# A change to a kernel

A Trainium2 kernel in raw Bass. Each change is traced through the code before it is run; then its result is given, and at the end why.

## The inputs

From the reference program:

~~~python
kernel_name = 'mk_rec_standalone_d1_rec_r8_b161b8'
~~~

The reference program's inputs, by name, type and shape:

~~~text
r_goby_idx: int32 [2048]
r_is_indel: int32 [2048]
r_matches_ref: int32 [2048]
r_from_seq: int32 [2048, 64]
r_to_seq: int32 [2048, 64]
r_count_fwd: int32 [2048]
r_count_rev: int32 [2048]
r_nwf_numbers: int32 [11, 2048, 32]
r_nwf_freqs: int32 [11, 2048, 32]
L0_rec_goby_emb: float32 [100, 4]
L0_rec_bool_emb: float32 [2, 2]
L0_rec_count_emb: float32 [12500, 5]
L0_rec_base_emb: float32 [85, 6]
L0_rec_seq_Wx: float32 [6, 256]
L0_rec_seq_Wh: float32 [64, 256]
L0_rec_seq_b: float32 [256]
L0_rec_nwf_num_emb: float32 [6, 1000, 4]
L0_rec_nwf_freq_emb: float32 [6, 1000, 4]
L0_rec_nwf_Wx: float32 [6, 8, 32]
L0_rec_nwf_Wh: float32 [6, 8, 32]
L0_rec_nwf_b: float32 [6, 32]
L0_rec_reduce_W: float32 [234, 64]
L0_rec_reduce_b: float32 [64]
~~~

## The kernel

This version passes the check below. Parts that the changes do not touch are left out, as marked.

~~~python
from contextlib import ExitStack
from itertools import zip_longest
import numpy as np
import concourse.bass as bass
from concourse import mybir
F32 = mybir.dt.float32
BF16 = mybir.dt.bfloat16
I32 = mybir.dt.int32
I16 = mybir.dt.int16
U8 = mybir.dt.uint8
ALU = mybir.AluOpType
ACT = mybir.ActivationFunctionType
P = 128
B = 2048
SLOTS = B // P
LANES = P
SEQ_T, NWF_T = 64, 32
TOK_ROWS = 96
SEQ_H, SEQ_E, VOCAB = 64, 6, 85
NWF_H, NWF_E, NWF_ROWS = 8, 8, 1000
FEATURES = 11
COLS = FEATURES * LANES
SETS = [(0, 2), (2, 2), (4, 2), (6, 2), (8, 1), (9, 2)]
NSETS = len(SETS)
OUT = 64
CH = 512
CELLS = []
for _r in range(NWF_T):
# ... lines 29 to 32 left out
CELLS.append(("nwf", NWF_T - 1, 1))
NCELLS = len(CELLS)
NUMBER = {x: n for n, x in enumerate(CELLS)}
PARTS = [((0, 512, ((0, 0, 256), (1, 256, 256))), (512, 512, ((2, 0, 256), (3, 256, 256)))),
         ((1152, 256, ((5, 0, 256),)), (1024, 128, ((4, 0, 128),)))]
GATES = [(2, ACT.Tanh), (0, ACT.Sigmoid), (1, ACT.Sigmoid), (3, ACT.Sigmoid)]
FORGET = 2
PAIRS = []
for _m in (0, 4, 1, 2, 3, 5):
    if SETS[_m][1] == 2:
        PAIRS += [[(_ty, _m, (0, 1)), (_ty, _m, (2, 3))] for _ty in range(2)]
    else:
        PAIRS.append([(_ty, _m, (0, 1, 2, 3)) for _ty in range(2)])
NPAIRS = len(PAIRS)
ALL_PAIRS = NPAIRS * NWF_T
SET_LAST = [max(j for j, pair in enumerate(PAIRS) if pair[0][1] == m) for m in range(NSETS)]
SHARE = 2 * FEATURES * B // P
PAIRS_AT = [[] for _ in CELLS]
SETS_AT = [[] for _ in CELLS]
for _r in range(NWF_T):
    _j = NPAIRS * _r
    _share = [2, 2, 2, 3, 2] if _r == 0 else [2, 2, 1, 2, 2, 2]
    _first = NUMBER["seq", 2 * _r, 0]
    for _k, _n in enumerate(_share):
        PAIRS_AT[_first + _k] = list(range(_j, _j + _n))
        _j += _n
        SETS_AT[_first + _k + 1] += [(_r, m) for m in range(NSETS)
                                     if _j - _n <= NPAIRS * _r + SET_LAST[m] < _j]
FIRST_ROUNDS = 1
ROUND_AT = {(0, 3)[_r - 1] if _r < 3 else NUMBER["nwf", _r - 2, 0]: _r for _r in range(FIRST_ROUNDS, NWF_T)}
PACKED = (0, 1, 6)
ROUND_AWAY = 3.0 * 2 ** 30
AHEAD, X_RING = 2, 3
LOW_RING, HIGH_RING, HOT_RING, KEPT_RING = 4, 5, 2, 4
def later_seq(n):
    kind, step, k = CELLS[n]
    s = 2 * step + k + AHEAD
    return s if kind == "seq" and s < 2 * SEQ_T else None
LAST = NCELLS - 1
FIRST_NWF = NUMBER["nwf", 0, 0]
LAST_SEQ = NUMBER["seq", SEQ_T - 1, 1]
USES = [("sx", _s) for _s in range(AHEAD)]
for _n in range(NCELLS):
    _x = [("x", _r, _m) for _r, _m in SETS_AT[_n]]
    if CELLS[_n][0] == "seq":
        USES += [("gate", _n, 0), *_x, ("gate", _n, 1)]
        if later_seq(_n) is not None:
# ... lines 80 to 86 left out
USE = {x: n for n, x in enumerate(USES)}
LOW_BASE, LOW_BITS = 128.0, 0x4300
X_ROWS = 9 * SEQ_E
C_ID, C_RED, C_DIAG, C_LOW, C_HIGH, C_SEQ, C_XP, C_SLOT, C_QUARTER, C_LOWER, C_UPPER, C_ALL = 0, 128, 192, 256, 257, 258, 259, 262, 266, 270, 271, 272
def at_least(eng, sem, value):
    if value > 0:
        eng.wait_ge(sem, value)
def build(nc, few, tokens, indices, goby_emb, bool_emb, count_emb, tables, seq_x_w, seq_h_w, rows, bias, rest_rows,
          seq_rows, dense_rows, consts, out):
    ctx = ExitStack()
    with ctx:
        def sb(name, shape, dt, stack=ctx):
            return stack.enter_context(nc.sbuf_tensor(name, shape, dt))
        def sem(name):
            return ctx.enter_context(nc.semaphore(name))
        low_dram = nc.dram_tensor("low_digits", [NWF_T, NPAIRS, 4, 2, CH], BF16, kind="Internal").ap()
        high_dram = nc.dram_tensor("high_digits", [NWF_T, NPAIRS, 4, 2, CH], U8, kind="Internal").ap()
        byte_dram = nc.dram_tensor("low_bytes", [NWF_T, NPAIRS, 4 * CH * 2], U8, kind="Internal").ap()
        tok_dram = nc.dram_tensor("seq_tokens", [SEQ_T, SLOTS // 2, 2, 2, LANES], BF16, kind="Internal").ap()
        cst = sb("cst", [P, C_ALL], F32)
        seq_wh = sb("seq_wh", [P, 4, SEQ_H], F32)
        seq_wx = sb("seq_wx", [P, 4, SEQ_H], BF16)
        seq_out_w = sb("seq_out_w", [P, OUT], F32)
        nwf_w = sb("nwf_w", [P, 2, NSETS, 4, 64], F32)
        nwf_bias = sb("nwf_bias", [P, NSETS, 4], F32)
        tab = sb("tab", [P, 3, 2 * NSETS, 32], BF16)
        seq_tab = sb("seq_tab", [P, 64], BF16)
        rest_w = sb("rest_w", [P, OUT], F32)
        small_w = sb("small_w", [P, 4, OUT], F32)
        small_rows = sb("small_rows", [P, SLOTS, 32], F32)
        few_idx = sb("few_idx", [P, 5, SLOTS], I32)
        nwf_rows = sb("nwf_rows", [P, 2, NSETS * 4, 8], F32)
        def gather_small(pool, places):
            for n, s in places:
                table = (goby_emb, bool_emb, bool_emb, count_emb, count_emb)[n]
                at, width = ((0, 4), (4, 2), (6, 2), (8, 5), (13, 5))[n]
                nc.gpsimd.indirect_dma_start(
                    out=small_rows[:, s, at:at + width], out_offset=None, in_=table,
                    in_offset=bass.IndirectOffsetOnAxis(ap=few_idx[:, n, s:s + 1], axis=0)).then_inc(s_gather, 16)
        SMALL = [(n, s) for n in range(5) for s in range(SLOTS)]
        FIRST_GATHER = 12
        seq_h = sb("seq_h", [P, 2, 2, CH], F32)
        nwf_h = [sb(f"nwf_h{k}", [P, p[1] + q[1]], F32) for k, (p, q) in enumerate(PARTS)]
        nwf_hq = [sb(f"nwf_hq{k}", [P, q[1]], F32) for k, (p, q) in enumerate(PARTS)]
        seq_c = sb("seq_c", [P, 2, 2 * CH], F32)
        nwf_c = [sb(f"nwf_c{k}", [P, p[1] + q[1]], F32) for k, (p, q) in enumerate(PARTS)]
        nwf_x = sb("nwf_x", [P, 2, COLS], F32)
# ... lines 134 to 139 left out
        kept = sb("kept", [P, KEPT_RING, 2, CH], F32)
# ... lines 141 to 149 left out
        W = SEQ_T * 2 * B // P
# ... lines 151 to 155 left out
        NT, XB = 2 * NSETS + 1, 4 * SEQ_H
        room = [0]
        def part_of(words):
            room[0] += words
            return spare[:, room[0] - words:room[0]]
        def by_table(flat):
            return flat.rearrange("p (n d) -> p n d", n=NT)
# ... lines 163 to 175 left out
        dense_w = end[:, dense_at:dense_at + 4 * FEATURES * OUT].rearrange("p (f s o) -> p f s o", f=FEATURES, s=4)
        ab = [ctx.enter_context(nc.psum_tensor(f"ab{n}", [P, 2, CH], F32)) for n in range(2)]
        f_ps = ctx.enter_context(nc.psum_tensor("f_ps", [P, 2, CH], F32))
        e_ps = ctx.enter_context(nc.psum_tensor("e_ps", [P, 2, CH], F32))
# ... lines 180 to 199 left out
        ab_ready = sem("ab_ready")
        ab_done = sem("ab_done")
        f_ready = sem("f_ready")
        f_done = sem("f_done")
        low_here = [sem(f"low_here{n}") for n in range(LOW_RING)]
        high_here = [sem(f"high_here{n}") for n in range(HIGH_RING)]
        hot_ready = sem("hot_ready")
        looked_up = sem("looked_up")
        kept_ready = sem("kept_ready")
        ig_ready = sem("ig_ready")
        c_scaled = sem("c_scaled")
        c_ready = sem("c_ready")
        tanh_ready = sem("tanh_ready")
        h_ready = sem("h_ready")
        q_moved = [sem(f"q_moved{k}") for k in range(2)]
# ... lines 215 to 218 left out
        dense_step = sem("dense_step")
# ... lines 220 to 222 left out
        def widths(n):
            kind, _, k = CELLS[n]
            return (CH, CH) if kind == "seq" else (PARTS[k][0][1], PARTS[k][1][1])
        def flat(bank):
            return bank[:, :, :].rearrange("p b c -> p (b c)")
        def in_sbuf(n):
            return slice(0, sum(widths(n)))
        def in_psum(n):
            wp, wq = widths(n)
            return slice(CH - wp, CH + wq)
        def h_of(n):
            kind, _, k = CELLS[n]
            return seq_h[:, k, :, :].rearrange("p b c -> p (b c)") if kind == "seq" else nwf_h[k][:, :]
        def c_of(n):
            kind, _, k = CELLS[n]
            return seq_c[:, k, :] if kind == "seq" else nwf_c[k][:, :]
        def begin_use(pe, what):
            at_least(pe, ab_done, USE[what] - 1)
            return ab[USE[what] % 2]
        def ab_is_done(eng, what):
            at_least(eng, ab_done, USE[what] + 1)
        chain = [0]
        def link(dve, ins):
            chain[0] += 1
            ins.then_inc(s_chain, 1)
            dve.wait_ge(s_chain, chain[0])
        def in_range(dve, near, wrap, src, rows, to=None):
            link(dve, nc.vector.tensor_scalar(near, src, float(-rows), float(rows - 1), ALU.max, ALU.min))
            link(dve, nc.vector.tensor_scalar(wrap, near, 0.0, float(rows), ALU.is_lt, ALU.mult))
            return nc.vector.tensor_tensor(near if to is None else to, near, wrap, ALU.add)
        def make_few(dve):
            dve.wait_ge(s_few, 16)
            for a, b, rows in ((0, 1, 100), (1, 3, 2), (3, 5, 12500)):
                link(dve, in_range(dve, few_f[:, a:b, :], few_idx[:, a:b, :], few_in[:, a:b, :], rows))
            nc.vector.tensor_copy(few_idx[:, :, :], few_f[:, :, :]).then_inc(s_few_idx, 1)
        def make_tokens(dve):
            dve.wait_ge(s_tokens, 16)
            in_range(dve, tok_near, tok_wrap, tok_raw, VOCAB, tok_of).then_inc(tokens_made, 1)
        def load_raw(sp, r):
            at_least(sp, digits_made, r - 1)
            sp.dma_start(raw[:, r % 2, :], indices[:, r, :]).then_inc(raw_here[r % 2], 16)
# ... lines 264 to 272 left out
        def store_digits(sp, r):
            sp.wait_ge(digits_made, r + 1)
            for to, of in ((low_dram[r, :, :, :, :].rearrange("j g u c -> (j g u c)"), low_of),
                           (byte_dram[r, :, :].rearrange("j c -> (j c)"), bytes_of),
                           (high_dram[r, :, :, :, :].rearrange("j g u c -> (j g u c)"), high_of)):
                sp.dma_start(to.rearrange("(p c) -> p c", p=P), of[:, r % 2, :]).then_inc(digits_stored[r % 2], 16)
        def in_parts(dve, parts, left, rest):
            for part in range(3):
                link(dve, nc.vector.tensor_copy(parts(part), left))
                if part < 2:
                    link(dve, nc.vector.tensor_tensor(rest, left, parts(part), ALU.subtract))
                left, rest = rest, left
# ... lines 285 to 294 left out
        def make_tables(dve):
            dve.wait_ge(s_tables, 16)
            in_parts(dve, lambda part: tab_p[:, part, :, :], tab_f, tab_r)
            nc.vector.tensor_copy(tab[:, :, :, :], tab_p[:, :, 0:2 * NSETS, :])
            for j in range(3):
                nc.vector.tensor_copy(seq_tab[:, 3 * SEQ_E * j:3 * SEQ_E * (j + 1)].rearrange("p (i d) -> p i d", i=3),
                                      tab_p[:, :, 2 * NSETS, 0:SEQ_E])
            nc.vector.memset(seq_tab[:, X_ROWS:X_ROWS + 3], 1.0)
# ... lines 303 to 310 left out
        def seq_compare(dve, s):
            at_least(dve, tok_here[s % 2], 16 * (s // 2 + 1))
            if s >= 2:
                at_least(dve, ab_ready, USE["sx", s - 2] + 1)
            nc.vector.tensor_scalar(seq_hot[:, s % 2, :], tok[:, s % 2, :], cst[0:TOK_ROWS, C_SEQ:C_SEQ + 1], None,
                                    ALU.is_equal).then_inc(seq_hot_ready, 1)
        def seq_lookup(pe, s):
            at_least(pe, seq_hot_ready, s + 1)
            to = begin_use(pe, ("sx", s))
            view = seq_hot[:, s % 2, :].rearrange("p (q h z l) -> p q h z l", q=2, h=2, z=2)
            for q in range(2):
                for z in range(2):
                    for c in range(2):
                        last = nc.tensor.matmul(to[64 * z + 32 * c:64 * z + 32 * c + 32, q, :],
                                                seq_tab[0:TOK_ROWS, 32 * c:32 * c + 32], view[:, q, :, z, :],
                                                start=True, stop=True)
            last.then_inc(ab_ready, 1)
        def seq_store_x(act, s):
            act.wait_ge(ab_ready, USE["sx", s] + 1)
            nc.scalar.copy(seq_x[:, s % X_RING, :, :], ab[USE["sx", s] % 2][:, :, :]).then_inc(ab_done, 1)
        def words_of(p):
            return low[:, p % LOW_RING, 0, :]
# ... lines 333 to 364 left out
        def look_up(pe, p):
            at_least(pe, hot_ready, p + 1)
            at_least(pe, kept_ready, p)
            for i, (ty, m, _) in enumerate(PAIRS[p % NPAIRS]):
                for part in range(3):
                    for g in range(4):
                        last = nc.tensor.matmul(e_ps[32 * g:32 * g + 32, i, :], tab[:, part, 2 * m + ty, :],
                                                hot[:, p % HOT_RING, g, i, :],
                                                start=(part == 0), stop=(part == 2))
            last.then_inc(looked_up, 1)
        def keep_wanted(dve, p):
            at_least(dve, high_here[p % HIGH_RING], 4 * 16 * (p // HIGH_RING + 1))
            at_least(dve, looked_up, p + 1)
            if p >= KEPT_RING:
                r, j = divmod(p - KEPT_RING, NPAIRS)
                dve.wait_ge(ab_ready, USE["x", r, PAIRS[j][0][1]] + 1)
            wanted = high[:, p % HIGH_RING, :, :].rearrange("p u c -> p (u c)")
            wanted = wanted.rearrange("p (c u) -> p u c" if p % NPAIRS in PACKED else "p (u c) -> p u c", u=2)
            nc.vector.scalar_tensor_tensor(out=kept[:, p % KEPT_RING, :, :], in0=wanted,
                                           scalar=cst[:, C_HIGH:C_HIGH + 1], in1=e_ps[:, :, :],
                                           op0=ALU.is_equal, op1=ALU.mult).then_inc(kept_ready, 1)
        def set_input(pe, r, m):
            first, last_pair = SET_LAST[m] - (SETS[m][1] == 2), SET_LAST[m]
            at_least(pe, kept_ready, NPAIRS * r + last_pair + 1)
            to = begin_use(pe, ("x", r, m))
            n = SETS[m][1] * LANES
            units = [(ty, k, q, p, i) for p in range(first, last_pair + 1)
                     for i, (ty, _, quads) in enumerate(PAIRS[p]) for k, q in enumerate(quads)]
            for ty, k, q, p, i in units:
                last = nc.tensor.matmul(to[32 * q:32 * q + 32, 0, 0:n], cst[:, C_RED + 32 * ty:C_RED + 32 * ty + 32],
                                        kept[:, (NPAIRS * r + p) % KEPT_RING, i, k * n:(k + 1) * n],
                                        start=(ty == 0), stop=(ty == 1))
            last.then_inc(ab_ready, 1)
        def sum_sets(pe, n):
            for r, m in SETS_AT[n]:
                set_input(pe, r, m)
        def store_x(act, r, m):
            f, count = SETS[m]
            what = ("x", r, m)
            act.wait_ge(ab_ready, USE[what] + 1)
            nc.scalar.copy(nwf_x[:, r % 2, f * LANES:(f + count) * LANES],
                           ab[USE[what] % 2][:, 0, 0:count * LANES]).then_inc(ab_done, 1)
        def store_sets(act, n):
            for r, m in SETS_AT[n]:
                store_x(act, r, m)
        def gate(pe, n, g):
            kind, step, k = CELLS[n]
            place = GATES[g][0]
            h = h_of(n)
            wp = widths(n)[0]
            if g == 0:
                if kind == "seq":
                    ab_is_done(pe, ("sx", 2 * step + k))
                else:
                    ab_is_done(pe, ("x", step, 3 if k == 0 else 5))
                if step:
                    at_least(pe, h_ready, NUMBER[kind, step - 1, k] + 1)
                    if kind == "nwf":
                        pe.wait_ge(q_moved[k], 32 * step)
            if g == FORGET:
                at_least(pe, c_ready, n)
                bank = f_ps
            else:
                bank = begin_use(pe, ("gate", n, g))
            def tiles(lhs, rhs, spans, start, stop):
                for block, span in enumerate(spans):
                    if span is None:
                        continue
                    a, b = span
                    for half in range(2):
                        rows = slice(64 * half, 64 * half + 64)
                        to = 64 * (half ^ block)
                        cols = slice(CH - wp + a, CH - wp + b) if block == 0 else slice(CH + a, CH + b)
                        last = nc.tensor.matmul(flat(bank)[to:to + 64, cols], lhs(rows, half, block),
                                                rhs(rows, block, a, b), start=start, stop=stop)
                return last
            def h_rhs(rows, block, a, b):
                if kind == "nwf" and block:
                    return nwf_hq[k][rows, a:b]
                return h[rows, wp * block + a:wp * block + b]
            if kind == "seq":
                x = seq_x[:, (2 * step + k) % X_RING, :, :]
                every = ((0, CH), (0, CH))
                last = tiles(lambda rows, half, block: seq_wx[rows, place, :],
                             lambda rows, block, a, b: x[rows, block, a:b], every, True, not step)
                if step:
                    last = tiles(lambda rows, half, block: seq_wh[rows, place, :], h_rhs, every, False, True)
            else:
                x = nwf_x[:, step % 2, :]
                for sets in zip_longest(*(block[2] for block in PARTS[k])):
                    spans = [s and (s[1], s[1] + s[2]) for s in sets]
                    last = tiles(lambda rows, half, block: nwf_w[rows, 1 - half, sets[block][0], place, :],
                                 lambda rows, block, a, b: x[rows, PARTS[k][block][0] + a:PARTS[k][block][0] + b],
                                 spans, True, not step)
                    if step:
                        last = tiles(lambda rows, half, block: nwf_w[rows, half, sets[block][0], place, :],
                                     h_rhs, spans, False, True)
            last.then_inc(f_ready if g == FORGET else ab_ready, 1)
        def pieces(n, g):
            kind, _, k = CELLS[n]
            wp = widths(n)[0]
            if kind == "seq":
                return [(block, CH * block, CH, None) for block in range(2)]
            return [(block, wp * block + a, c, nwf_bias[:, m, GATES[g][0]:GATES[g][0] + 1])
                    for block in range(2) for m, a, c in PARTS[k][block][2]]
        def at_h(to, of, parts, function):
            for block, a, c, bias in parts:
                for half in range(2):
                    rows = slice(64 * half, 64 * half + 64) if block else slice(0, P)
                    there = slice(64 - 64 * half, 128 - 64 * half) if block else rows
                    if block or not half:
                        last = nc.scalar.activation(to[rows, a:a + c], of[there, a:a + c], function,
                                                    bias=0.0 if bias is None else bias[there, :])
            return last
        def in_place(to, of, n, g):
            if CELLS[n][0] == "seq":
                return nc.scalar.activation(to, of, GATES[g][1])
            for _, a, c, bias in pieces(n, g):
                last = nc.scalar.activation(to[:, a:a + c], of[:, a:a + c], GATES[g][1], bias=bias)
            return last
        def activate(act, n, g):
            what = ("gate", n, g)
            act.wait_ge(ab_ready, USE[what] + 1)
            at_least(act, h_ready if g == 3 else ig_ready, n - 1)
            to, of = gates[g][:, n % 2, in_sbuf(n)], flat(ab[USE[what] % 2])[:, in_psum(n)]
            if g == 3 and CELLS[n][0] == "seq":
                last = at_h(to, of, pieces(n, g), GATES[g][1])
            else:
                last = in_place(to, of, n, g)
            last.then_inc(ab_done, 1)
        def activate_f(act, n):
            act.wait_ge(f_ready, n + 1)
            f = flat(f_ps)[:, in_psum(n)]
            in_place(f, f, n, FORGET).then_inc(f_done, 1)
        def input_product(pool, n):
            cols = in_sbuf(n)
            ab_is_done(pool, ("gate", n, 1))
            at_least(pool, c_ready, n)
            nc.gpsimd.tensor_tensor(ig[:, cols], gates[0][:, n % 2, cols], gates[1][:, n % 2, cols],
                                    ALU.mult).then_inc(ig_ready, 1)
        def scale_c(dve, n):
            if n == 0:
                dve.wait_ge(state_set, 1)
            dve.wait_ge(f_done, n + 1)
            f = flat(f_ps)[:, in_psum(n)]
            nc.vector.tensor_tensor(f, c_of(n), f, ALU.mult).then_inc(c_scaled, 1)
        def add_c(dve, n):
            dve.wait_ge(c_scaled, n + 1)
            dve.wait_ge(ig_ready, n + 1)
            nc.vector.tensor_tensor(c_of(n), ig[:, in_sbuf(n)], flat(f_ps)[:, in_psum(n)],
                                    ALU.add).then_inc(c_ready, 1)
        def tanh_of(act, n):
            wp, wq = widths(n)
            at_least(act, c_ready, n + 1)
            at_least(act, h_ready, n)
            if CELLS[n][0] == "seq":
                last = at_h(tanh_c[:, in_sbuf(n)], c_of(n), [(0, 0, wp, None), (1, wp, wq, None)], ACT.Tanh)
            else:
                last = nc.scalar.activation(tanh_c[:, in_sbuf(n)], c_of(n), ACT.Tanh)
            last.then_inc(tanh_ready, 1)
        def new_h(pool, n):
            cols = in_sbuf(n)
            at_least(pool, tanh_ready, n + 1)
            ab_is_done(pool, ("gate", n, 3))
            kind, step, k = CELLS[n]
            if kind == "nwf" and step:
                pool.wait_ge(q_moved[k], 32 * step)
            nc.gpsimd.tensor_tensor(h_of(n), gates[3][:, n % 2, cols], tanh_c[:, cols],
                                    ALU.mult).then_inc(h_ready, 1)
        def place_nwf_w(act, z):
            for s in range(8):
                last = nc.scalar.activation(nwf_w[:, z, :, :, 8 * s:8 * s + 8].rearrange("p m g u -> p (m g) u"),
                                            nwf_rows[:, z, :, :], ACT.Copy, scale=cst[:, C_DIAG + 8 * s:C_DIAG + 8 * s + 1])
            last.then_inc(nwf_w_ready, 1)
        def move_q(sp, n):
            _, step, k = CELLS[n]
            wp, wq = widths(n)
            sp.wait_ge(h_ready, n + 1)
            for half in range(2):
                sp.dma_start(nwf_hq[k][64 * half:64 * half + 64, :], nwf_h[k][64 - 64 * half:128 - 64 * half, wp:wp + wq]
                             ).then_inc(q_moved[k], 16)
        def load_later(sp, p):
            if p < ALL_PAIRS:
                load_pair(sp, p)
        def place_dense_w(dve):
            dve.wait_ge(dense_here, 16)
            nc.vector.tensor_tensor(dense_w, dense_row[:, :, None, :].to_broadcast([P, FEATURES, 4, OUT]),
                                    cst[:, None, C_SLOT:C_SLOT + 4, None].to_broadcast([P, FEATURES, 4, OUT]),
                                    ALU.mult).then_inc(dense_ready, 1)
        def place_small_w(dve):
            dve.wait_ge(s_late, 32)
            nc.vector.tensor_tensor(small_w[:, :, :], rest_w[:, None, :].to_broadcast([P, 4, OUT]),
                                    cst[:, C_QUARTER:C_QUARTER + 4, None].to_broadcast([P, 4, OUT]),
                                    ALU.mult).then_inc(small_w_ready, 1)
        def sums_of(quad):
            bank = e_ps if quad < 2 else ab[USE["dense"] % 2]
            return bank[:, quad % 2, 0:4 * OUT]
        def dense_nwf(pe, k):
            pe.wait_ge(h_ready, NUMBER["nwf", NWF_T - 1, k] + 1)
            (pat, wp, _), (qat, wq, _) = PARTS[k]
            for block, at, w, a in ((0, pat, wp, 0), (1, qat, wq, wp)):
                pe.wait_ge(dense_step, 2 * k + block + 1)
                for j in range(w // LANES):
                    for r in range(4):
                        rows = slice(32 * r, 32 * r + 32)
                        last = nc.tensor.matmul(sums_of(r ^ (2 * block)), nwf_h[k][rows, a + j * LANES:a + (j + 1) * LANES],
                                                dense_w[rows, at // LANES + j, :, :].rearrange("p s o -> p (s o)"),
                                                start=False, stop=(k == 1 and block == 1 and j == w // LANES - 1),
                                                skip_group_check=True)
                last.then_inc(dense_step, 1)
        with nc.Block() as block:
            @block.sync
# ... lines 577 to 616 left out
            def _(dve):
# ... lines 618 to 650 left out
                        place_dense_w(dve)
                    scale_c(dve, n)
                add_c(dve, LAST)
                dve.wait_ge(dense_step, 5)
                for z in range(2):
                    nc.vector.tensor_scalar(y[:, 8 * z:8 * z + 8, :].rearrange("b (q s) o -> b q (s o)", q=2),
                                            (e_ps, ab[USE["dense"] % 2])[z][:, :, 0:4 * OUT],
                                            0.0, None, ALU.max).then_inc(y_ready, 1)
            @block.gpsimd
            def _(pool):
# ... lines 661 to 684 left out
            def _(act):
# ... lines 686 to 695 left out
                for n in range(NCELLS):
                    is_seq = CELLS[n][0] == "seq"
                    if n == LAST:
                        tanh_of(act, n - 1)
                    if not is_seq:
                        store_sets(act, n)
                    activate(act, n, 0)
                    if is_seq:
                        if n:
                            tanh_of(act, n - 1)
                        store_sets(act, n)
                    activate(act, n, 1)
                    if not is_seq and n < LAST:
                        tanh_of(act, n - 1)
# ... lines 710 to 713 left out
                    if n == LAST_SEQ + 1:
                        act.wait_ge(ab_ready, USE[("small",)] + 1)
                        act.wait_ge(hot_ready, ALL_PAIRS)
                        nc.scalar.copy(small, ab[USE[("small",)] % 2][:, 0, :]).then_inc(ab_done, 1)
                tanh_of(act, LAST)
            @block.tensor
            def _(pe):
# ... lines 721 to 723 left out
                for n in range(NCELLS):
                    if n == NUMBER["nwf", 0, 0]:
                        pe.wait_ge(nwf_w_ready, 2)
                    pairs = PAIRS_AT[n]
                    if CELLS[n][0] == "seq":
                        gate(pe, n, 0)
                        for p in pairs[:1]:
                            look_up(pe, p)
                        sum_sets(pe, n)
                    else:
                        sum_sets(pe, n)
                        for p in pairs[:1]:
                            look_up(pe, p)
                        gate(pe, n, 0)
                    gate(pe, n, 1)
                    for p in pairs[1:]:
                        look_up(pe, p)
                    if later_seq(n) is not None:
                        seq_lookup(pe, later_seq(n))
                    gate(pe, n, FORGET)
                    gate(pe, n, 3)
                    if n == LAST_SEQ + 1:
                        pe.wait_ge(s_gather, 16 * len(SMALL))
                        to = begin_use(pe, ("small",))
                        rows = small_rows[:, :, :].rearrange("b s d -> b (s d)")
                        for q in range(4):
                            last = nc.tensor.transpose(to[:, 0, q * LANES:(q + 1) * LANES], rows[:, q * P:(q + 1) * P],
                                                       cst[:, C_ID:C_ID + P])
                        last.then_inc(ab_ready, 1)
                pe.wait_ge(s_late, 32)
                pe.wait_ge(h_ready, LAST_SEQ + 1)
# ... lines 755 to 762 left out
                for q in range(4):
                    last = nc.tensor.matmul(sums_of(q), small[:, q * LANES:(q + 1) * LANES],
                                            small_w[:, :, :].rearrange("p s o -> p (s o)"),
                                            start=False, stop=False, skip_group_check=True)
                last.then_inc(dense_step, 1)
                pe.wait_ge(dense_ready, 1)
                for k in range(2):
                    dense_nwf(pe, k)
def constants():
    c = np.zeros((P, C_ALL), np.float32)
    c[:, C_ID:C_ID + P] = np.eye(P, dtype=np.float32)
    p = np.arange(P)
    quarter, high, dim = p // 32, (p % 32) // 4, p % 4
    for ty in range(2):
        c[p, C_RED + 32 * ty + 8 * quarter + 4 * ty + dim] = 1.0
    c[:, C_DIAG:C_DIAG + 64] = (p[:, None] % 64) // 8 == np.arange(64)[None, :] // 8
    c[:, C_LOW] = LOW_BASE + p
    c[:, C_LOWER] = p
    c[:, C_UPPER] = ROUND_AWAY + 256 * p
    c[:, C_HIGH] = high
    c[:, C_SEQ] = np.where(p < VOCAB, p, -1)
    c[:, C_QUARTER:C_QUARTER + 4] = p[:, None] // 32 == np.arange(4)[None, :]
    c[:, C_SLOT:C_SLOT + 4] = (p[:, None] % 32) // 8 == np.arange(4)[None, :]
    row = p % 64
    for j in range(3):
        c[:, C_XP + j] = (row // (3 * SEQ_E) == j) * (row < X_ROWS) + (row == X_ROWS + j)
    return c
def laid_out(f):
# ... lines 791 to 795 left out
    for j, pair in enumerate(PAIRS):
        for u, (ty, m, quads) in enumerate(pair):
# ... lines 798 to 803 left out
    for ty, k in enumerate(("L0_rec_nwf_num_emb", "L0_rec_nwf_freq_emb")):
# ... lines 805 to 810 left out
    seq_x_w[:, :X_ROWS, :] = np.tile(f["L0_rec_seq_Wx"], (9, 1))
    seq_x_w[:, X_ROWS:X_ROWS + 3, :] = f["L0_rec_seq_b"]
    seq_h_w = np.tile(f["L0_rec_seq_Wh"], (2, 1)).reshape(P, 4, SEQ_H)
    by_row = [np.tile(f[k].transpose(1, 0, 2).reshape(NWF_H, NSETS * 4, 8), (8, 1, 1))
              for k in ("L0_rec_nwf_Wh", "L0_rec_nwf_Wx")]
    rows = np.stack([np.concatenate(by_row), np.concatenate(by_row[::-1])], axis=1)
    bias = np.tile(f["L0_rec_nwf_b"].reshape(NSETS, 4, NWF_H).transpose(2, 0, 1), (SLOTS, 1, 1))
    w, b = f["L0_rec_reduce_W"], f["L0_rec_reduce_b"]
    rest_rows = np.zeros((4, 32, OUT), np.float32)
    rest_rows[:, :19] = np.concatenate([w[0:8], w[136:146], b[None, :]])
    dense_rows = np.tile(w[146:234].reshape(FEATURES, NWF_H, OUT).transpose(1, 0, 2), (SLOTS, 1, 1))
# ... lines 822 to 824 left out
_NAMES = ["few", "tokens", "indices", "goby_emb", "bool_emb", "count_emb", "tables", "seq_x_w", "seq_h_w", "rows",
          "bias", "rest_rows", "seq_rows", "dense_rows", "consts"]
def kernel(**inputs):
# ... lines 828 to 831 left out
    for name, a in zip(_NAMES, laid_out({k: np.asarray(v) for k, v in inputs.items()})):
        a = np.ascontiguousarray(a)
        arrays[f"in_{name}"] = a
        args.append(nc.dram_tensor(f"in_{name}", a.shape, mybir.dt.from_np(a.dtype), kind="ExternalInput").ap())
    args.append(nc.dram_tensor("out_y", (B, OUT), F32, kind="ExternalOutput").ap())
# ... lines 837 to 840 left out
~~~

## The check

Each version is built for the chip and then run in the instruction-level simulator with its race detector on. The run must end, and the outputs must be finite and agree with the reference within bounds. A version can fail by a data race, a semaphore race, a deadlock, NaN or inf, wrong values, a read of memory that it has not written, or a refusal by the build. The simulator fills memory that was never written with NaN and refuses most reads of bytes that still belong to an earlier tile.

## Change 1, to the kernel above

~~~diff
--- before.py
+++ after.py
@@ -1,5 +1,4 @@
 from contextlib import ExitStack
-from itertools import zip_longest
 import numpy as np
 import concourse.bass as bass
 from concourse import mybir
@@ -33,22 +32,23 @@
 CELLS.append(("nwf", NWF_T - 1, 1))
 NCELLS = len(CELLS)
 NUMBER = {x: n for n, x in enumerate(CELLS)}
-PARTS = [((0, 512, ((0, 0, 256), (1, 256, 256))), (512, 512, ((2, 0, 256), (3, 256, 256)))),
-         ((1152, 256, ((5, 0, 256),)), (1024, 128, ((4, 0, 128),)))]
+PARTS = [((0, 512, 0), (512, 512, 1)), ((1152, 256, 3), (1024, 128, 2))]
+X_TO, H_TO = (1, 3), (0, 2)
 GATES = [(2, ACT.Tanh), (0, ACT.Sigmoid), (1, ACT.Sigmoid), (3, ACT.Sigmoid)]
 FORGET = 2
 PAIRS = []
-for _m in (0, 4, 1, 2, 3, 5):
+for _m in (0, 1, 4, 2, 3, 5):
     if SETS[_m][1] == 2:
         PAIRS += [[(_ty, _m, (0, 1)), (_ty, _m, (2, 3))] for _ty in range(2)]
     else:
         PAIRS.append([(_ty, _m, (0, 1, 2, 3)) for _ty in range(2)])
 NPAIRS = len(PAIRS)
 ALL_PAIRS = NPAIRS * NWF_T
-SET_LAST = [max(j for j, pair in enumerate(PAIRS) if pair[0][1] == m) for m in range(NSETS)]
+SUMS = [((0, 1), 0, 512), ((4,), 1024, 128), ((2, 3), 512, 512), ((5,), 1152, 256)]
+SUM_PAIRS = [[j for j, pair in enumerate(PAIRS) if pair[0][1] in s[0]] for s in SUMS]
 SHARE = 2 * FEATURES * B // P
 PAIRS_AT = [[] for _ in CELLS]
-SETS_AT = [[] for _ in CELLS]
+SUMS_AT = [[] for _ in CELLS]
 for _r in range(NWF_T):
     _j = NPAIRS * _r
     _share = [2, 2, 2, 3, 2] if _r == 0 else [2, 2, 1, 2, 2, 2]
@@ -56,14 +56,14 @@
     for _k, _n in enumerate(_share):
         PAIRS_AT[_first + _k] = list(range(_j, _j + _n))
         _j += _n
-        SETS_AT[_first + _k + 1] += [(_r, m) for m in range(NSETS)
-                                     if _j - _n <= NPAIRS * _r + SET_LAST[m] < _j]
+        SUMS_AT[_first + _k + 1] += [(_r, i) for i, pairs in enumerate(SUM_PAIRS)
+                                     if _j - _n <= NPAIRS * _r + pairs[-1] < _j]
 FIRST_ROUNDS = 1
 ROUND_AT = {(0, 3)[_r - 1] if _r < 3 else NUMBER["nwf", _r - 2, 0]: _r for _r in range(FIRST_ROUNDS, NWF_T)}
 PACKED = (0, 1, 6)
 ROUND_AWAY = 3.0 * 2 ** 30
 AHEAD, X_RING = 2, 3
-LOW_RING, HIGH_RING, HOT_RING, KEPT_RING = 4, 5, 2, 4
+LOW_RING, HIGH_RING, HOT_RING, KEPT_RING = 4, 5, 2, 5
 def later_seq(n):
     kind, step, k = CELLS[n]
     s = 2 * step + k + AHEAD
@@ -73,7 +73,7 @@
 LAST_SEQ = NUMBER["seq", SEQ_T - 1, 1]
 USES = [("sx", _s) for _s in range(AHEAD)]
 for _n in range(NCELLS):
-    _x = [("x", _r, _m) for _r, _m in SETS_AT[_n]]
+    _x = [("x", _r, _i) for _r, _i in SUMS_AT[_n]]
     if CELLS[_n][0] == "seq":
         USES += [("gate", _n, 0), *_x, ("gate", _n, 1)]
         if later_seq(_n) is not None:
@@ -107,15 +107,16 @@
         seq_wh = sb("seq_wh", [P, 4, SEQ_H], F32)
         seq_wx = sb("seq_wx", [P, 4, SEQ_H], BF16)
         seq_out_w = sb("seq_out_w", [P, OUT], F32)
-        nwf_w = sb("nwf_w", [P, 2, NSETS, 4, 64], F32)
-        nwf_bias = sb("nwf_bias", [P, NSETS, 4], F32)
+        large_w = sb("large_w", [P, 2, 2, 4, 32], F32)
+        small_cell_w = sb("small_cell_w", [P, 2, 2, 4, 64], F32)
+        nwf_bias = sb("nwf_bias", [P, 4, 4], F32)
         tab = sb("tab", [P, 3, 2 * NSETS, 32], BF16)
         seq_tab = sb("seq_tab", [P, 64], BF16)
         rest_w = sb("rest_w", [P, OUT], F32)
         small_w = sb("small_w", [P, 4, OUT], F32)
         small_rows = sb("small_rows", [P, SLOTS, 32], F32)
         few_idx = sb("few_idx", [P, 5, SLOTS], I32)
-        nwf_rows = sb("nwf_rows", [P, 2, NSETS * 4, 8], F32)
+        nwf_rows = sb("nwf_rows", [P, 2, 4, 4, 8], F32)
         def gather_small(pool, places):
             for n, s in places:
                 table = (goby_emb, bool_emb, bool_emb, count_emb, count_emb)[n]
@@ -201,6 +202,8 @@
         ab_done = sem("ab_done")
         f_ready = sem("f_ready")
         f_done = sem("f_done")
+        x_part = [sem(f"x_part{b}") for b in range(2)]
+        h_part = [sem(f"h_part{b}") for b in range(2)]
         low_here = [sem(f"low_here{n}") for n in range(LOW_RING)]
         high_here = [sem(f"high_here{n}") for n in range(HIGH_RING)]
         hot_ready = sem("hot_ready")
@@ -377,55 +380,105 @@
             at_least(dve, looked_up, p + 1)
             if p >= KEPT_RING:
                 r, j = divmod(p - KEPT_RING, NPAIRS)
-                dve.wait_ge(ab_ready, USE["x", r, PAIRS[j][0][1]] + 1)
+                dve.wait_ge(ab_ready, USE["x", r, [j in pairs for pairs in SUM_PAIRS].index(True)] + 1)
             wanted = high[:, p % HIGH_RING, :, :].rearrange("p u c -> p (u c)")
             wanted = wanted.rearrange("p (c u) -> p u c" if p % NPAIRS in PACKED else "p (u c) -> p u c", u=2)
             nc.vector.scalar_tensor_tensor(out=kept[:, p % KEPT_RING, :, :], in0=wanted,
                                            scalar=cst[:, C_HIGH:C_HIGH + 1], in1=e_ps[:, :, :],
                                            op0=ALU.is_equal, op1=ALU.mult).then_inc(kept_ready, 1)
-        def set_input(pe, r, m):
-            first, last_pair = SET_LAST[m] - (SETS[m][1] == 2), SET_LAST[m]
-            at_least(pe, kept_ready, NPAIRS * r + last_pair + 1)
-            to = begin_use(pe, ("x", r, m))
-            n = SETS[m][1] * LANES
-            units = [(ty, k, q, p, i) for p in range(first, last_pair + 1)
-                     for i, (ty, _, quads) in enumerate(PAIRS[p]) for k, q in enumerate(quads)]
-            for ty, k, q, p, i in units:
-                last = nc.tensor.matmul(to[32 * q:32 * q + 32, 0, 0:n], cst[:, C_RED + 32 * ty:C_RED + 32 * ty + 32],
-                                        kept[:, (NPAIRS * r + p) % KEPT_RING, i, k * n:(k + 1) * n],
-                                        start=(ty == 0), stop=(ty == 1))
+        def sum_up(pe, r, i):
+            sets, _, cols = SUMS[i]
+            at_least(pe, kept_ready, NPAIRS * r + SUM_PAIRS[i][-1] + 1)
+            to = begin_use(pe, ("x", r, i))
+            units = [(ty, m, quads, p, u) for p in SUM_PAIRS[i] for u, (ty, m, quads) in enumerate(PAIRS[p])]
+            for ty, m, quads, p, u in sorted(units):
+                of = kept[:, (NPAIRS * r + p) % KEPT_RING, u, :]
+                if len(sets) == 2:
+                    places = [(2 * sets.index(m) + quads[0] // 2, 0)]
+                else:
+                    places = [(q, k * cols) for k, q in enumerate(quads)]
+                for group, a in places:
+                    last = nc.tensor.matmul(to[32 * group:32 * group + 32, 0, 0:cols],
+                                            cst[:, C_RED + 32 * ty:C_RED + 32 * ty + 32], of[:, a:a + cols],
+                                            start=(ty == 0), stop=(ty == 1))
             last.then_inc(ab_ready, 1)
-        def sum_sets(pe, n):
-            for r, m in SETS_AT[n]:
-                set_input(pe, r, m)
-        def store_x(act, r, m):
-            f, count = SETS[m]
-            what = ("x", r, m)
+        def sums(pe, n):
+            for r, i in SUMS_AT[n]:
+                sum_up(pe, r, i)
+        def store_x(act, r, i):
+            _, at, cols = SUMS[i]
+            what = ("x", r, i)
             act.wait_ge(ab_ready, USE[what] + 1)
-            nc.scalar.copy(nwf_x[:, r % 2, f * LANES:(f + count) * LANES],
-                           ab[USE[what] % 2][:, 0, 0:count * LANES]).then_inc(ab_done, 1)
-        def store_sets(act, n):
-            for r, m in SETS_AT[n]:
-                store_x(act, r, m)
+            nc.scalar.copy(nwf_x[:, r % 2, at:at + cols], ab[USE[what] % 2][:, 0, 0:cols]).then_inc(ab_done, 1)
+        def store_sums(act, n):
+            for r, i in SUMS_AT[n]:
+                store_x(act, r, i)
+        def inputs_here(pe, n):
+            kind, step, k = CELLS[n]
+            if kind == "seq":
+                ab_is_done(pe, ("sx", 2 * step + k))
+            else:
+                ab_is_done(pe, ("x", step, 2 if k == 0 else 3))
+            if step:
+                at_least(pe, h_ready, NUMBER[kind, step - 1, k] + 1)
+                if kind == "nwf":
+                    pe.wait_ge(q_moved[k], 32 * step)
+        def begin_gate(pe, n, g):
+            if g == FORGET:
+                at_least(pe, c_ready, n)
+                return f_ps
+            return begin_use(pe, ("gate", n, g))
+        def gates_of_large(pe, n, first, second):
+            step = CELLS[n][1]
+            if first == 0:
+                inputs_here(pe, n)
+            banks = {first: begin_gate(pe, n, first)}
+            def x_part_of(block, g, start):
+                for r in range(4):
+                    to = 32 * (r ^ X_TO[block])
+                    last = nc.tensor.matmul(banks[g][to:to + 32, block, :],
+                                            large_w[32 * r:32 * r + 32, 1, block, GATES[g][0], :],
+                                            nwf_x[32 * r:32 * r + 32, step % 2, CH * block:CH * block + CH],
+                                            start=start, stop=(not start or not step))
+                return last
+            def h_part_of(block, g, start):
+                h = nwf_hq[0] if block else nwf_h[0][:, 0:CH]
+                for r in range(4):
+                    to = 32 * (r ^ H_TO[block])
+                    last = nc.tensor.matmul(banks[g][to:to + 32, block, :],
+                                            large_w[32 * r:32 * r + 32, 0, block, GATES[g][0], :],
+                                            h[32 * r:32 * r + 32, :], start=start, stop=not start)
+                return last
+            done = {g: f_ready if g == FORGET else ab_ready for g in (first, second)}
+            if not step:
+                banks[second] = begin_gate(pe, n, second)
+                for g in (first, second):
+                    x_part_of(0, g, True)
+                    x_part_of(1, g, True).then_inc(done[g], 1)
+                return
+            turn = 2 * (step - 1) + (first != 0) + 1
+            for block in range(2):
+                x_part_of(block, first, True).then_inc(x_part[block], 1)
+                if block == 0:
+                    banks[second] = begin_gate(pe, n, second)
+                h_part_of(block, second, True).then_inc(h_part[block], 1)
+            for block in range(2):
+                pe.wait_ge(x_part[block], turn)
+                last = h_part_of(block, first, False)
+                if block:
+                    last.then_inc(done[first], 1)
+                pe.wait_ge(h_part[block], turn)
+                last = x_part_of(block, second, False)
+                if block:
+                    last.then_inc(done[second], 1)
         def gate(pe, n, g):
             kind, step, k = CELLS[n]
             place = GATES[g][0]
             h = h_of(n)
             wp = widths(n)[0]
             if g == 0:
-                if kind == "seq":
-                    ab_is_done(pe, ("sx", 2 * step + k))
-                else:
-                    ab_is_done(pe, ("x", step, 3 if k == 0 else 5))
-                if step:
-                    at_least(pe, h_ready, NUMBER[kind, step - 1, k] + 1)
-                    if kind == "nwf":
-                        pe.wait_ge(q_moved[k], 32 * step)
-            if g == FORGET:
-                at_least(pe, c_ready, n)
-                bank = f_ps
-            else:
-                bank = begin_use(pe, ("gate", n, g))
+                inputs_here(pe, n)
+            bank = begin_gate(pe, n, g)
             def tiles(lhs, rhs, spans, start, stop):
                 for block, span in enumerate(spans):
                     if span is None:
@@ -451,22 +504,21 @@
                     last = tiles(lambda rows, half, block: seq_wh[rows, place, :], h_rhs, every, False, True)
             else:
                 x = nwf_x[:, step % 2, :]
-                for sets in zip_longest(*(block[2] for block in PARTS[k])):
-                    spans = [s and (s[1], s[1] + s[2]) for s in sets]
-                    last = tiles(lambda rows, half, block: nwf_w[rows, 1 - half, sets[block][0], place, :],
-                                 lambda rows, block, a, b: x[rows, PARTS[k][block][0] + a:PARTS[k][block][0] + b],
-                                 spans, True, not step)
-                    if step:
-                        last = tiles(lambda rows, half, block: nwf_w[rows, half, sets[block][0], place, :],
-                                     h_rhs, spans, False, True)
+                spans = [(0, c) for _, c, _ in PARTS[k]]
+                last = tiles(lambda rows, half, block: small_cell_w[rows, 1 - half, 1 - block, place, :],
+                             lambda rows, block, a, b: x[rows, PARTS[k][block][0] + a:PARTS[k][block][0] + b],
+                             spans, True, not step)
+                if step:
+                    last = tiles(lambda rows, half, block: small_cell_w[rows, half, 1 - block, place, :],
+                                 h_rhs, spans, False, True)
             last.then_inc(f_ready if g == FORGET else ab_ready, 1)
         def pieces(n, g):
             kind, _, k = CELLS[n]
             wp = widths(n)[0]
             if kind == "seq":
                 return [(block, CH * block, CH, None) for block in range(2)]
-            return [(block, wp * block + a, c, nwf_bias[:, m, GATES[g][0]:GATES[g][0] + 1])
-                    for block in range(2) for m, a, c in PARTS[k][block][2]]
+            return [(block, wp * block, c, nwf_bias[:, place, GATES[g][0]:GATES[g][0] + 1])
+                    for block, (_, c, place) in enumerate(PARTS[k])]
         def at_h(to, of, parts, function):
             for block, a, c, bias in parts:
                 for half in range(2):
@@ -533,8 +585,13 @@
                                     ALU.mult).then_inc(h_ready, 1)
         def place_nwf_w(act, z):
             for s in range(8):
-                last = nc.scalar.activation(nwf_w[:, z, :, :, 8 * s:8 * s + 8].rearrange("p m g u -> p (m g) u"),
-                                            nwf_rows[:, z, :, :], ACT.Copy, scale=cst[:, C_DIAG + 8 * s:C_DIAG + 8 * s + 1])
+                nc.scalar.activation(small_cell_w[:, z, :, :, 8 * s:8 * s + 8].rearrange("p m g u -> p (m g) u"),
+                                     nwf_rows[:, z, 2:4, :, :].rearrange("p m g u -> p (m g) u"), ACT.Copy,
+                                     scale=cst[:, C_DIAG + 8 * s:C_DIAG + 8 * s + 1])
+            for s in range(4):
+                last = nc.scalar.activation(large_w[:, z, :, :, 8 * s:8 * s + 8].rearrange("p m g u -> p (m g) u"),
+                                            nwf_rows[:, z, 0:2, :, :].rearrange("p m g u -> p (m g) u"), ACT.Copy,
+                                            scale=cst[:, C_SLOT + s:C_SLOT + s + 1])
             last.then_inc(nwf_w_ready, 1)
         def move_q(sp, n):
             _, step, k = CELLS[n]
@@ -559,17 +616,31 @@
         def sums_of(quad):
             bank = e_ps if quad < 2 else ab[USE["dense"] % 2]
             return bank[:, quad % 2, 0:4 * OUT]
-        def dense_nwf(pe, k):
-            pe.wait_ge(h_ready, NUMBER["nwf", NWF_T - 1, k] + 1)
-            (pat, wp, _), (qat, wq, _) = PARTS[k]
+        def dense_large(pe):
+            pe.wait_ge(h_ready, NUMBER["nwf", NWF_T - 1, 0] + 1)
+            for block in range(2):
+                for turn in range(2):
+                    pe.wait_ge(dense_step, 2 * block + turn + 1)
+                    for f in range(2):
+                        for r in range(4):
+                            group = r ^ X_TO[block]
+                            m, k = 2 * block + group // 2, turn ^ (group // 2)
+                            at = CH * block + (2 * k + f) * LANES
+                            last = nc.tensor.matmul(sums_of(2 * (group % 2) + k), nwf_h[0][32 * r:32 * r + 32, at:at + LANES],
+                                                    dense_w[32 * r:32 * r + 32, 2 * m + f, :, :].rearrange("p s o -> p (s o)"),
+                                                    start=False, stop=False, skip_group_check=True)
+                    last.then_inc(dense_step, 1)
+        def dense_small(pe):
+            pe.wait_ge(h_ready, NUMBER["nwf", NWF_T - 1, 1] + 1)
+            (pat, wp, _), (qat, wq, _) = PARTS[1]
             for block, at, w, a in ((0, pat, wp, 0), (1, qat, wq, wp)):
-                pe.wait_ge(dense_step, 2 * k + block + 1)
+                pe.wait_ge(dense_step, 4 + block + 1)
                 for j in range(w // LANES):
                     for r in range(4):
                         rows = slice(32 * r, 32 * r + 32)
-                        last = nc.tensor.matmul(sums_of(r ^ (2 * block)), nwf_h[k][rows, a + j * LANES:a + (j + 1) * LANES],
+                        last = nc.tensor.matmul(sums_of(r ^ (2 * block)), nwf_h[1][rows, a + j * LANES:a + (j + 1) * LANES],
                                                 dense_w[rows, at // LANES + j, :, :].rearrange("p s o -> p (s o)"),
-                                                start=False, stop=(k == 1 and block == 1 and j == w // LANES - 1),
+                                                start=False, stop=(block == 1 and j == w // LANES - 1),
                                                 skip_group_check=True)
                 last.then_inc(dense_step, 1)
         with nc.Block() as block:
@@ -651,7 +722,7 @@
                         place_dense_w(dve)
                     scale_c(dve, n)
                 add_c(dve, LAST)
-                dve.wait_ge(dense_step, 5)
+                dve.wait_ge(dense_step, 7)
                 for z in range(2):
                     nc.vector.tensor_scalar(y[:, 8 * z:8 * z + 8, :].rearrange("b (q s) o -> b q (s o)", q=2),
                                             (e_ps, ab[USE["dense"] % 2])[z][:, :, 0:4 * OUT],
@@ -698,12 +769,12 @@
                     if n == LAST:
                         tanh_of(act, n - 1)
                     if not is_seq:
-                        store_sets(act, n)
+                        store_sums(act, n)
                     activate(act, n, 0)
                     if is_seq:
                         if n:
                             tanh_of(act, n - 1)
-                        store_sets(act, n)
+                        store_sums(act, n)
                     activate(act, n, 1)
                     if not is_seq and n < LAST:
                         tanh_of(act, n - 1)
@@ -725,13 +796,22 @@
                     if n == NUMBER["nwf", 0, 0]:
                         pe.wait_ge(nwf_w_ready, 2)
                     pairs = PAIRS_AT[n]
+                    if CELLS[n][0] == "nwf" and CELLS[n][2] == 0:
+                        sums(pe, n)
+                        for p in pairs[:1]:
+                            look_up(pe, p)
+                        gates_of_large(pe, n, 0, 1)
+                        for p in pairs[1:]:
+                            look_up(pe, p)
+                        gates_of_large(pe, n, FORGET, 3)
+                        continue
                     if CELLS[n][0] == "seq":
                         gate(pe, n, 0)
                         for p in pairs[:1]:
                             look_up(pe, p)
-                        sum_sets(pe, n)
+                        sums(pe, n)
                     else:
-                        sum_sets(pe, n)
+                        sums(pe, n)
                         for p in pairs[:1]:
                             look_up(pe, p)
                         gate(pe, n, 0)
@@ -766,8 +846,8 @@
                                             start=False, stop=False, skip_group_check=True)
                 last.then_inc(dense_step, 1)
                 pe.wait_ge(dense_ready, 1)
-                for k in range(2):
-                    dense_nwf(pe, k)
+                dense_large(pe)
+                dense_small(pe)
 def constants():
     c = np.zeros((P, C_ALL), np.float32)
     c[:, C_ID:C_ID + P] = np.eye(P, dtype=np.float32)
@@ -811,10 +891,13 @@
     seq_x_w[:, :X_ROWS, :] = np.tile(f["L0_rec_seq_Wx"], (9, 1))
     seq_x_w[:, X_ROWS:X_ROWS + 3, :] = f["L0_rec_seq_b"]
     seq_h_w = np.tile(f["L0_rec_seq_Wh"], (2, 1)).reshape(P, 4, SEQ_H)
-    by_row = [np.tile(f[k].transpose(1, 0, 2).reshape(NWF_H, NSETS * 4, 8), (8, 1, 1))
-              for k in ("L0_rec_nwf_Wh", "L0_rec_nwf_Wx")]
-    rows = np.stack([np.concatenate(by_row), np.concatenate(by_row[::-1])], axis=1)
-    bias = np.tile(f["L0_rec_nwf_b"].reshape(NSETS, 4, NWF_H).transpose(2, 0, 1), (SLOTS, 1, 1))
+    of_h, of_x = [np.tile(f[k].transpose(1, 0, 2).reshape(NWF_H, NSETS, 4, 8), (8, 1, 1, 1))
+                  for k in ("L0_rec_nwf_Wh", "L0_rec_nwf_Wx")]
+    rows = np.stack([np.stack([np.concatenate([k[:, 0:4:2], k[:, 4:6]], axis=1) for k in (of_h, of_x)], axis=1),
+                     np.stack([np.concatenate([j[:, 1:4:2], k[:, 4:6]], axis=1)
+                               for j, k in ((of_h, of_x), (of_x, of_h))], axis=1)]).reshape(P, 2, 4, 4, 8)
+    bias_of = np.tile(f["L0_rec_nwf_b"].reshape(NSETS, 4, NWF_H).transpose(2, 0, 1), (8, 1, 1))
+    bias = np.concatenate([bias_of[:, [0, 3, 4, 5]], bias_of[:, [1, 2, 4, 5]]])
     w, b = f["L0_rec_reduce_W"], f["L0_rec_reduce_b"]
     rest_rows = np.zeros((4, 32, OUT), np.float32)
     rest_rows[:, :19] = np.concatenate([w[0:8], w[136:146], b[None, :]])
~~~

### Trace

1. Hunks in order.
 - `zip_longest` import removed.
 - `PARTS` becomes (column, width, bias place); `X_TO`, `H_TO` are new; set order becomes (0,1,4,2,3,5).
 - `SUMS`, `SUM_PAIRS`, `SUMS_AT` replace `SET_LAST`, `SETS_AT`; `KEPT_RING` goes 4 to 5; `USES` keys follow.
 - `nwf_w` splits into `large_w`, `small_cell_w`; `nwf_bias` and `nwf_rows` shrink.
 - Semaphores `x_part[2]`, `h_part[2]` are new.
 - `keep_wanted` wait, `sum_up`, `store_x`, `inputs_here`, `begin_gate`, `gates_of_large`: `ab`, `f_ps`.
 - `gate`, `pieces`, `place_nwf_w`: new weight and bias indices.
 - `dense_large`, `dense_small`; final `dense_step` wait 5 to 7.
 - The PE loop gets a branch for large cells that ends in `continue`.
 - Host `rows` and `bias` rebuilt.

2. Pair order. Set 0 has pairs 0,1; set 1 has 2,3; set 4 has 4; set 2 has 5,6; set 3 has 7,8; set 5 has 9,10. `SUM_PAIRS` is [0..3],[4],[5..8],[9,10]. Later rounds share [2,2,1,2,2,2], so the sums fall at +2, +3, +5, +6. Round 0 with [2,2,2,3,2] puts them at +2, +3, +4, +5.

3. Does the kept ring stall? `keep_wanted` for p=5 waits for sum 0, issued at +2 before `look_up(5)`. p=9 waits for sum 1; p=10 waits for sum 2, issued at the start of cell 4. In round 1, p=14 waits for pair 9, sum 3 of round 0, at cell 5, and sum 0 comes at cell 7. Sum 2 of round 1 needs p=19, which frees pair 14 of sum 0. With the printed PE order no cycle shows here; `compare_pair` and the DVE loop are left out.

4. `sum_up`: are partial sums cleared? `sorted(units)` runs all ty=0 first with start, then ty=1. For sets (0,1) the quadrants are 0..3, once each per ty; set 5 uses `(q, k*256)`, set 4 `(q, k*128)`. The Trainium skill's PSUM page gives the zero region as bank by written quadrants, so a start in one quadrant spares the others.

5. Large weights. x rows r hold set r//2, u=r%2. Block 0 goes to r^1, keeping the set; block 1 goes to r^3, exchanging halves. Output rows 0..63 are sets 0,3 and rows 64..127 sets 1,2, matching bias [0,3,4,5] and [1,2,4,5]. `nwf_hq` is h exchanged by 64, and H_TO 2 returns it to its own quadrant. Lhs rows need sets 0,2 below and 1,3 above: `k[:, 0:4:2]` and `j[:, 1:4:2]`, with z=0 for h and z=1 for x in both halves. Small indices `1 - block` pick set 5 then 4. The values agree.

6. Do row tiles collide? In block 0, x of row tile q^1 and h of row tile q meet in quadrant q of one bank. `pe.wait_ge(x_part[block], turn)` separates them for the first gate and `h_part` for the second. Turns are 1,2 at step 1, 31,32 at step 16 and 61,62 at step 31; each call increments each semaphore once. The two gates use different banks. Matmuls complete in program order per the TensorE page, so the increment on r=3 covers r=0..2.

7. Are the second gate's waits early enough? `begin_gate(pe, n, 1)` needs the use before gate 0 released, which is the x copy ACT makes before `activate(act, n, 0)`. Gate 3 needs gate 0 released. Neither needs a later PE instruction. The hq reads precede the final x matmul of gate 3, whose increment leads through ACT to `new_h` and only then `move_q`.

8. Dense. Turn 0, block 0: groups 0..3 go to sums 0,2,1,3, distinct banks for the four row tiles; both f of one r share a bank and row tile. Steps: 1 after small, then 2,3,4,5, then 6,7; DVE waits 7. Columns `(2k+f)*LANES` and feature `2m+f` match the layout.

9. Space. `nwf_w` was 12288 B; the two new tensors take 2048+4096; `kept` gains 4096; rows and bias lose 544. Net growth is negative. The rearranged views merge evenly (64·4 and 32·4), and operands start at 0/32/64/96. The load of `nwf_rows` is left out.

10. The PE branch. Which code below it belonged to large cells too? The loop's tail holds `if n == LAST_SEQ + 1:` with the `s_gather` wait, `begin_use(pe, ("small",))`, four transposes and `last.then_inc(ab_ready, 1)`. The new branch runs `continue` before it. Is cell LAST_SEQ + 1 a large one?

11. The lines building `CELLS` are left out, so the order is derived. `_share` gives round 0 five cells and each later round six; assignments to `PAIRS_AT[_first + _k]` would overwrite each other if rounds were shorter. The total is 128+64=192 = 5+31·6+1, the last being the appended ("nwf",31,1). Round 31 thus occupies 185..190. In the passing code ("nwf",31,0) waits for the x of set 3, whose pairs 7,8 are looked up at +4 and summed at +5, so it cannot stand before 190. It is cell 190. The remaining places 185..189 hold four seq cells and ("nwf",30,1). If that small cell is anywhere but 189, then LAST_SEQ is 189 and LAST_SEQ + 1 is 190, a large cell. The single look-up at place +2 suggests the small cell is at +2, as does interleaving; 189 is not strictly excluded.

12. Following that order: at n=190 PE takes the large branch and continues, so the transposes are never emitted. ACT at n=190 executes `act.wait_ge(ab_ready, USE[("small",)] + 1)`. PE at n=191 comes to later uses: `begin_use` waits `ab_done` for USE-1. Counting uses, sum 3 of round 31 takes the place after small; its increment of `ab_ready` could satisfy ACT's small wait by count if PE got that far.

13. Correction to the stall in step 12. The x use is small+1, so its begin needs `ab_done` of use small-1 (gate 3 of 190), which ACT can give. PE issues sum 3 and `ab_ready` reaches small+1, letting ACT pass with a wrong bank. ACT then waits in `store_x` for USE+1 = small+2. PE's gate 0 of cell 191 first does `ab_is_done(pe, ("x", 31, 3))`, needing `ab_done` small+2, so PE waits for that store and ACT waits for an increment that PE has not reached. A closed wait results, one increment being missing for good.

14. Weighing. Layout, weights, row-tile ordering and dense counts close. The one fault is the small transpose skipped by `continue`; given the derived cell order, ACT in `store_x` and PE in `inputs_here` wait on each other on every schedule. ACT's wrong copy of `small` before it would reach no output before the stop. The forecast is a hang, with the unseen order of ("nwf",30,1) the only reserve.

Verdict before the run: it deadlocks (chance of passing: 12 in 100).

### Result

The version deadlocked.

~~~text
DeadlockException: Deadlock detected!
simulate(): machine quiescent with 7 timeline(s) still parked — deadlock:
  Core 0: PE waits for ACT, ACT waits for PE.
  Core 0: PE is stuck at I-33564 (EventSemaphore, just before kernel.py:491): ab_done (Sem124) is 829 and must be >= 830. ACT I-13324 (TensorCopy, kernel.py:412) would add 1, but ACT is stuck at it; 3 more instructions would add to it.
  Core 0: ACT is stuck at I-13324 (TensorCopy, kernel.py:412): ab_ready (Sem123) is 829 and must be >= 830. PE I-33573 (Matmult, kernel.py:491) would add 1, but comes 9 instructions after I-33564, where PE is stuck; 2 more instructions would add to it.
  Core 0: SP is stuck at I-3179 (DMACopy, kernel.py:684): y_ready (Sem156) is 0 and must be >= 1. DVE I-7562 (TensorScalarPtr, kernel.py:727) would add 1, but comes 3 instructions after I-7557, where DVE is stuck; 1 more instruction would add to it.
  Core 0: DVE is stuck at I-7557 (TensorTensor, kernel.py:562): f_done (Sem126) is 191 and must be >= 192. ACT I-13335 (Activation, kernel.py:535) would add 1, but comes 8 instructions after I-13324, where ACT is stuck.
  Core 0: PL is stuck at I-9338 (EventSemaphore, just before kernel.py:555): ab_done (Sem124) is 829 and must be >= 832. ACT I-13324 (TensorCopy, kernel.py:412) would add 1, but ACT is stuck at it; 3 more instructions would add to it.
~~~

## Trying a fix

Steps 10 to 13 found it. The `continue` drops the small use, number 828; sum 3 of round 31 is use 829, whose increment made `ab_ready` 829. ACT's copy at line 412 needs 830, and PE needs `ab_done` 830 from that copy.

~~~diff
--- before.py
+++ after.py
@@ -805,22 +805,22 @@
                             look_up(pe, p)
                         gates_of_large(pe, n, FORGET, 3)
-                        continue
-                    if CELLS[n][0] == "seq":
-                        gate(pe, n, 0)
-                        for p in pairs[:1]:
+                    else:
+                        if CELLS[n][0] == "seq":
+                            gate(pe, n, 0)
+                            for p in pairs[:1]:
+                                look_up(pe, p)
+                            sums(pe, n)
+                        else:
+                            sums(pe, n)
+                            for p in pairs[:1]:
+                                look_up(pe, p)
+                            gate(pe, n, 0)
+                        gate(pe, n, 1)
+                        for p in pairs[1:]:
                             look_up(pe, p)
-                        sums(pe, n)
-                    else:
-                        sums(pe, n)
-                        for p in pairs[:1]:
-                            look_up(pe, p)
-                        gate(pe, n, 0)
-                    gate(pe, n, 1)
-                    for p in pairs[1:]:
-                        look_up(pe, p)
-                    if later_seq(n) is not None:
-                        seq_lookup(pe, later_seq(n))
-                    gate(pe, n, FORGET)
-                    gate(pe, n, 3)
+                        if later_seq(n) is not None:
+                            seq_lookup(pe, later_seq(n))
+                        gate(pe, n, FORGET)
+                        gate(pe, n, 3)
                     if n == LAST_SEQ + 1:
                         pe.wait_ge(s_gather, 16 * len(SMALL))
~~~

Every cell now reaches the `LAST_SEQ + 1` test, so the transposes fill use 828 after gate 3 and its increment restores both counts. No semaphore or space is added. The dense steps still total 7 and their quadrants recount correctly. The remaining risk is a wrong value or a race in the final phase, which the stop hid, or in left-out lines that use the new pair order. Chance of passing: 85 in 100.

The patched version passed the check.

The run confirms that letting large cells fall through to the tail ends the wait, with outputs within bounds and no race reported; the patched version was not run on a chip. The patch cures the fault: it emits the missing transposes and their increment, and moves no other PE instruction. It gives up no part of the change, and the printed code shows no other block that a large cell needed and the `continue` skipped.

## Why change 1 failed

A counted wait needs every increment that `USE` numbers up to the use it waits for: an entry that PE never emits shifts every later count by one, and ACT's own `n == LAST_SEQ + 1` block still counts it. The rule comes from the code and the message. Before the change, all cells, large ones too, fell through to the tail. A chip would hang too, since the semaphore waits are in the program (not run).

The trace in hindsight. Step 10 found the skipped tail, step 11 placed cell 190, and step 13 gave the closed wait. One detail of step 13 is false: ACT does not pass "with a wrong bank". It reads `ab[USE[("small",)] % 2]`, the right bank with stale contents, while the sum of the next use goes to the other bank. The closed wait does not depend on this. In step 3, p=19 does not free the slot of pair 14: it takes that slot after sum 0 has read it, which leaves the step's conclusion as it was.

Step 11 rested on a guess about the left-out `CELLS` lines, that ("nwf", 30, 1) is not cell 189; the result settles it, since only a large cell at `LAST_SEQ + 1` loses the tail. Step 3 rested partly on left-out DVE lines and `compare_pair`, and step 9 on the left-out load of `nwf_rows`; the patched version's pass in the simulator supports both there, and settles nothing about the chip. The trace named no second fault, and the pass showed none.

To carry over. When a new branch in an unrolled per-cell loop ends in `continue`, list every block below it that the branch's cells still need, those that fire on a special cell number included, and check whether another engine still counts that block's increment.
